# A change to a kernel

A Trainium2 kernel in raw Bass. Each change is traced through the code before it is run; then its result is given, and at the end why.

## The inputs

From the reference program:

~~~python
kernel_name = 'mk_vit_tower_cls_d1_tok_img1024_r4_28602a'
~~~

The reference program's inputs, by name, type and shape:

~~~text
x: float32 [8, 512, 256, 4]
cls_tok: float32 [1, 1, 256]
L0_tok_weight: float32 [256, 4]
L0_tok_weighted_sum: float32 [256, 256]
L0_attn_WQ: float32 [256, 256]
L0_attn_WK: float32 [256, 256]
L0_attn_WV: float32 [256, 256]
L0_attn_WO: float32 [256, 256]
L0_ffn_router_w: float32 [256, 8]
L0_ffn_router_b: float32 [8]
L0_ffn_w1: float32 [8, 256, 64]
L0_ffn_w2: float32 [8, 64, 1024]
L0_ffn_lin2_w: float32 [1024, 256]
L0_ffn_lin2_b: float32 [256]
~~~

## The kernel

This version passes the check below. Parts that the changes do not touch are left out, as marked.

~~~python
from contextlib import ExitStack
import concourse.bass as bass
from concourse import mybir
ALU = mybir.AluOpType
ACT = mybir.ActivationFunctionType
AX_X = mybir.AxisListType.X
F32 = mybir.dt.float32
BF16 = mybir.dt.bfloat16
P = 128
B, S, IN, DD = 8, 512, 256, 4
D, NH, DK = 256, 16, 16
NE, RK, F = 8, 64, 1024
NT = S // P
KX = IN * DD // P
HT = D // P
NC = NE * RK // P
NF = F // P
CHUNKS = 4 * NT
EPS = 1e-5
MASKED = -1e30
Q_PART = (0, 0, 1, 1, 0, 2)
K_PART = (0, 1, 0, 1, 2, 0)
STACK = DK * len(Q_PART)
MAX_UNITS = [(qt, h, n) for qt, n in ((0, 4), (1, 2), (2, 1), (3, 1)) for h in range(0, NH, n)]
EXP_UNITS = [[(j, 1) for j in range(4)], [(j, 1) for j in range(4)], [(0, 2), (2, 2)], [(0, 4)]]
# ... lines 26 to 56 stand in the diff
    [("ws", 0), ("ws", 1), ("wt",), ("wrep",)] + [("wtok", k) for k in range(KX)]
    + [("czt", 0), ("czt", 1), ("ck",), ("cv",)]
# ... lines 59 to 68 left out
def wait(eng, sem, value):
    if isinstance(value, int) and value <= 0:
        return
    eng.wait_ge(sem, value)
def first(b):
    return isinstance(b, int) and b == 0
# ... lines 75 to 80 left out
def units_of(c):
    n = S_EXP + sum(len(EXP_UNITS[k % NT]) for k in range(c))
    return [(n + i, j, w) for i, (j, w) in enumerate(EXP_UNITS[c % NT])]
class Steps:
    def __init__(self, eng, sem):
        self.eng, self.sem, self.base, self.n = eng, sem, 0, 0
# ... lines 87 to 96 left out
def build(nc, x, cls_tok, weight, wsum, WQ, WK, WV, WO, rw, rb, w1, w2, lw, lb, out):
    ctx = ExitStack()
    with ctx:
        def sb(name, shape, dt=F32):
            return ctx.enter_context(nc.sbuf_tensor(name, shape, dt))
        def sem(name):
            return ctx.enter_context(nc.semaphore(name))
        bank = [ctx.enter_context(nc.psum_tensor(f"bank{i}", [P, 512], F32)) for i in range(8)]
        scratch = nc.dram_tensor("qk_parts", (3, 4 * P, S), BF16, kind="Internal").ap()
        ident = sb("ident", [P, P])
        identb = sb("identb", [P, P], BF16)
        maskq = sb("maskq", [P, P], BF16)
        maskk = sb("maskk", [P, P], BF16)
# ... lines 110 to 116 stand in the diff
        wT = sb("wT", [DD, D])
        wtok = sb("wtok", [P, KX, D])
        wq = sb("wq", [P, HT, 2 * D])
# ... lines 120 to 126 stand in the diff
        bias = sb("bias", [P, D])
        vcls = sb("vcls", [P, NH, DK + 1])
        kc = sb("kc", [P, HT])
        kblk = sb("kblk", [P, HT, NH])
        xin = sb("xin", [P, 2, IN * DD])
        xT = sb("xT", [P, 4, 4 * P])
        hn = sb("hn", [P, NT, D])
        hc = sb("hc", [P, NT, D])
        x1 = sb("x1", [P, NT, D])
        x1b = sb("x1b", [P, NT, D])
        z = sb("z", [P, NT, D])
        zT = sb("zT", [P, HT, S])
        aT = sb("aT", [P, HT, S])
        stats = sb("stats", [P, NT, 6])
# ... lines 141 to 147 stand in the diff
        va = sb("va", [P, NT, NH, 2 * DK])
        cs = sb("cs", [P, NT, NH])
# ... lines 150 to 152 left out
        mT = sb("mT", [P, S], BF16)
# ... lines 154 to 156 left out
        ot = sb("ot", [P, 2, S])
# ... lines 158 to 161 left out
        lmax = sb("lmax", [P, NT])
# ... lines 163 to 167 left out
        tm = sb("tm", [P, 2, NE * RK])
        tT = sb("tT", [P, NC, S])
# ... lines 170 to 174 left out
        rest = tm
# ... lines 176 to 179 left out
        tok_w, attn_w, cls_in, ffn_in, ffn_w, last_bias = (
            sem(n) for n in ("tok_w", "attn_w", "cls_in", "ffn_in", "ffn_w", "last_bias"))
        x_full = [sem(f"x_full{i}") for i in range(2)]
        consts = sem("consts")
        dve_step = sem("dve_step")
        identb_ready, stack_set, va_set = sem("identb_ready"), sem("stack_set"), sem("va_set")
        kblk_ready, vcls_ready = sem("kblk_ready"), sem("vcls_ready")
# ... lines 187 to 193 stand in the diff
        qs_max = sem("qs_max")
        pv_used = sem("pv_used")
        pv_full, ot_ready = sem("pv_full"), sem("ot_ready")
        num_ready, at_ready = sem("num_ready"), sem("at_ready")
        x1b_ready = sem("x1b_ready")
# ... lines 199 to 201 left out
        def d_at(part, name, b):
            n = OFFSET[part][name]
            i, k = n % SLOTS, n // SLOTS
            return bank[5 + i], d_full[i], d_free[i], k if part == "pro" else b * (BODY_USES // SLOTS) + k
# ... lines 206 to 208 left out
        def written(eng, part, name, b):
            ps, full, free, k = d_at(part, name, b)
            eng.wait_ge(full, k + 1)
            return ps, free
        def taken(eng, part, name, b):
            ps, full, free, k = d_at(part, name, b)
            eng.wait_ge(free, k + 1)
        def scored(eng, n, b):
            ps, full, free, k = s_at(n, b)
            eng.wait_ge(full, k + 1)
            return ps, free
        def score_taken(eng, n, b):
            ps, full, free, k = s_at(n, b)
# ... lines 222 to 224 left out
        def _(sp):
            def load_x(b, t):
                if t >= 2:
                    written(sp, brought_up(b)[0], ("xt", t - 2, 1), brought_up(b)[1])
                elif not first(b):
                    written(sp, brought_up(b - 1)[0], ("xt", t + 2, 1), brought_up(b - 1)[1])
# ... lines 231 to 238 stand in the diff
                sp.wait_ge(scr_w, 3 * 16 * b + 48)
                for j in range(len(Q_PART)):
# ... lines 241 to 250 left out
            sp.dma_start(hc[:, 0, :], cls_tok[0].broadcast_to([P, D])).then_inc(cls_in, 16)
            load_x(0, 0)
            load_x(0, 1)
            sp.dma_start(wq[:, :, 0:D], WQ.rearrange("(k p) n -> p k n", p=P)).then_inc(attn_w, 16)
            sp.dma_start(wq[:, :, D:2 * D], WK.rearrange("(k p) n -> p k n", p=P)).then_inc(attn_w, 16)
# ... lines 256 to 262 stand in the diff
            sp.dma_start(bias[:, :], lb.rearrange("(a n) -> a n", a=1).broadcast_to([P, D])).then_inc(last_bias, 16)
            load_x(0, 2)
            load_x(0, 3)
            sp.dma_start(w2_sb[:, :, :], w2.rearrange("e r f -> (e r) f").rearrange("(c p) f -> p c f", p=P)).then_inc(ffn_w, 16)
            sp.dma_start(lw_sb[:, :, :], lw.rearrange("(c p) n -> p c n", p=P)).then_inc(ffn_w, 16)
# ... lines 268 to 288 left out
        def _(pool):
            G = nc.gpsimd
            step = Steps(pool, consts)
            step(G.memset(ident[:, :], 0.0))
# ... lines 293 to 299 stand in the diff
                                 pattern=[[P, 4], [1, P]], channel_multiplier=-4))
            step(G.affine_select(out=spread[:, :, :], in_=spread[:, :, :], compare_op=ALU.is_ge, fill=0.0, base=3,
# ... lines 302 to 323 left out
            step(G.affine_select(out=sel, in_=sel, compare_op=ALU.not_equal, fill=-1.0, base=-NH,
                            pattern=[[-1, NH]], channel_multiplier=1))
            assert step.n == CONSTS
# ... lines 327 to 335 stand in the diff
            def cls_values(b):
                pool.wait_ge(pcls_ready, b + 1)
                if first(b):
                    pool.wait_ge(vcls_ready, 2)
                wait(pool, num_ready, 4 * b)
# ... lines 341 to 344 left out
            def add_bias(part, b, j, tiles):
                taken(pool, part, ("wo", tiles - 1), b)
                wait(pool, out_stored, 16 * j)
                if first(j):
                    pool.wait_ge(last_bias, 16)
                G.tensor_tensor(x1b[:, 0:tiles, :], x1[:, 0:tiles, :],
                                bias[:, :].rearrange("p (a d) -> p a d", a=1).broadcast_to([P, tiles, D]),
# ... lines 352 to 367 stand in the diff
                turn("body", b)
            turn("last", B - 1, False)
        @block.scalar
        def _(act):
            A = nc.scalar
# ... lines 373 to 400 stand in the diff
                        wait(act, lin_full, b)
                    else:
                        act.wait_ge(g_used, (NF - 1) * b + f - 2)
                    ps, free = written(act, part, ("w2", f), b)
                    A.activation(g[:, f % 3, 0:n], ps[:, 0:n], ACT.Gelu).then_inc(free, 1)
            def exps(b, c):
                q, kt = (c - 2) // NT, (c - 2) % NT
                if kt == NT - 1:
                    wait(act, pv_full, 4 * b + q + 1)
                else:
                    wait(act, pv_used, (CHUNKS - 4) * b + (NT - 1) * q + kt + 1)
                n = S - P * (c % NT)
                for u, j, w in units_of(c):
# ... lines 414 to 423 stand in the diff
                A.activation(hc[:, :, :], hn[:, :, :], ACT.Copy).then_inc(hc_ready, 1)
            def turn(part, b, n, new=True):
                copy_h(b)
                gelus(part, b, n)
                act.wait_ge(cs_ready, b + 1)
                wait(act, ocls_ready, b)
# ... lines 430 to 450 stand in the diff
                turn("body", b, S)
            turn("last", B - 1, S, False)
            gelus("end", B, S)
        @block.vector
# ... lines 455 to 466 stand in the diff
                V.tensor_tensor(dif, even[:, :, 1], odd[:, :, 1], ALU.subtract)
                step(V.tensor_tensor(var, even[:, :, 2], odd[:, :, 2], ALU.add))
                V.tensor_scalar(mean, mean, 0.5, None, ALU.mult)
# ... lines 470 to 491 stand in the diff
                ps, free = written(dve, part, ("bt", q), b)
                group = ps[:, :].rearrange("p (t h d) -> p t h d", t=NT, h=4)
                wait(dve, at_ready, 4 * b + q)
                V.tensor_tensor(num[:, :, :, :], group[:, :, :, 0:DK + 1], ocls[:, :, 4 * q:4 * q + 4, :], ALU.add).then_inc(free, 1)
                taken(dve, part, ("bt", q), b)
                V.reciprocal(rden[:, :, :], num[:, :, :, DK]).then_inc(num_ready, 1)
                dve.wait_ge(num_ready, 4 * b + q + 1)
                o = at[:, :, 4 * DK * q:4 * DK * (q + 1)].rearrange("p t (h d) -> p t h d", h=4)
                r = rden[:, :, :].rearrange("p t (h a) -> p t h a", a=1).broadcast_to([P, NT, 4, DK])
                V.tensor_tensor(o, num[:, :, :, 0:DK], r, ALU.mult).then_inc(at_ready, 1)
            def router(part, b, j, tiles):
                ps, free = written(dve, part, ("rt",), b)
                logits = ps[:, 0:tiles * NE].rearrange("p (t e) -> p t e", e=NE)
# ... lines 505 to 512 stand in the diff
                step(V.tensor_tensor(own_lg, own_lg, over_experts(lsum), ALU.mult))
                shape = [P, tiles, NE, NE]
# ... lines 515 to 522 left out
                step(V.tensor_reduce(rank[:, 0:tiles, :], gt, AX_X, ALU.add))
# ... lines 524 to 550 stand in the diff
            def finish(b, tiles):
                dve.wait_ge(lin_full, b + 1)
                dve.wait_ge(x1b_ready, b + 1)
                for t in range(tiles):
                    V.tensor_tensor(x1b[:, t, :], bank[3 + t // 2][:, D * (t % 2):D * (t % 2 + 1)], x1b[:, t, :], ALU.add).then_inc(out_ready, 1)
            def maxima(b):
                ps, free = scored(dve, S_CLS, b)
                wait(dve, pcls_ready, b)
                V.tensor_copy(cs[:, :, :], ps[:, 0:NT * NH].rearrange("p (t h) -> p t h", h=NH)).then_inc(free, 1)
                for i, (qt, h, w) in enumerate(MAX_UNITS):
                    n = P * (qt + 1)
                    ps, free = scored(dve, S_MAX + i, b)
# ... lines 563 to 568 left out
                V.tensor_tensor(lo, top[:, :, :], hi, ALU.subtract).then_inc(mhl_ready, 1)
                dve.wait_ge(mhl_ready, b + 1)
                step(V.tensor_tensor(msum[:, :, :], hi, lo, ALU.add))
                V.tensor_tensor(cs[:, :, :], cs[:, :, :], msum[:, :, :], ALU.subtract).then_inc(cs_ready, 1)
            def max_rows(b):
# ... lines 574 to 595 stand in the diff
            V.memset(vcls[:, :, DK:DK + 1], 1.0).then_inc(vcls_ready, 1)
            V.tensor_copy(ks[STACK:P, :, :], select[STACK:P, :].rearrange("p (h a) -> p h a", a=1).broadcast_to([P - STACK, NH, S])).then_inc(stack_set, 1)
            taken(dve, "pro", ("wrep",), 0)
            for k in range(KX):
                ps, free = written(dve, "pro", ("wtok", k), 0)
# ... lines 601 to 604 left out
            ins.then_inc(kblk_ready, 1)
# ... lines 606 to 613 stand in the diff
            per = step.n - before
# ... lines 615 to 621 left out
        def _(pe):
            T = nc.tensor
            def d_bank(part, name, b):
                ps, full, free, k = d_at(part, name, b)
                wait(pe, free, k)
                return ps, full
            def s_bank(n, b):
                ps, full, free, k = s_at(n, b)
                wait(pe, free, k)
                return ps, full
            def transpose_tiles(part, name, b, src, tiles):
                for ht in range(HT):
                    ps, full = d_bank(part, (name, ht), b)
# ... lines 635 to 656 stand in the diff
                    ins = T.matmul(ps[:, 0:width], lhs(k), rhs(k), start=(k == 0), stop=(k == HT - 1))
                ins.then_inc(full, 1)
            def qk_tile(part, b, j):
                project(part, ("qk", j), b, lambda k: wq[:, k, j * P:(j + 1) * P], lambda k: zT[:, k, :], S)
            def back(part, b, q):
                pe.wait_ge(ot_ready, 4 * b + q + 1)
                ps, full = d_bank(part, ("bt", q), b)
                for t in range(NT):
                    ins = T.transpose(ps[:, t * P:(t + 1) * P], ot[:, q % 2, t * P:(t + 1) * P], ident[:, :])
                ins.then_inc(full, 1)
# ... lines 667 to 696 stand in the diff
                ps, full = d_bank(part, ("rt",), b)
# ... lines 698 to 717 stand in the diff
                    if first(b):
# ... lines 719 to 734 stand in the diff
                taken(pe, part, ("qk", 1), turn_)
                if first(b):
# ... lines 737 to 743 stand in the diff
                qt, h0, w = MAX_UNITS[i]
                n = P * (qt + 1)
                ps, full = s_bank(S_MAX + i, b)
                if i == 0:
                    pe.wait_ge(scr_r, 2 * len(Q_PART) * 16 * (b + 1))
                for j in range(w):
                    T.matmul(ps[:, j * n:(j + 1) * n], qs[0:STACK, h0 + j, qt * P:(qt + 1) * P], ks[0:STACK, h0 + j, 0:n],
                             start=True, stop=False, skip_group_check=True)
                    ins = T.matmul(ps[:, (j + 1) * n - P:(j + 1) * n], identb[:, :], maskq[:, :],
                                   start=False, stop=True, skip_group_check=True)
                ins.then_inc(full, 1)
            def turn_maxima(b):
                pe.wait_ge(mhl_ready, b + 1)
                ps, full = s_bank(S_MT, b)
                for t in range(NT):
                    ins = T.matmul(ps[STACK:P, t * P:(t + 1) * P], mhl[:, t, :], identb[:, :], start=True, stop=True)
                ins.then_inc(full, 1)
            def exp_unit(b, c, u, j, w):
                kt, n = c % NT, S - P * (c % NT)
                ps, full = s_bank(u, b)
                for i in range(w):
                    h = 4 * (c // NT) + j + i
                    T.matmul(ps[:, i * n:(i + 1) * n], ks[:, h, kt * P:(kt + 1) * P], qs[:, h, kt * P:S],
                             start=True, stop=False, skip_group_check=True)
                    ins = T.matmul(ps[:, i * n:i * n + P], identb[:, :], maskk[:, :], start=False, stop=True, skip_group_check=True)
                ins.then_inc(full, 1)
            def values(b, c):
                q, kt = c // NT, c % NT
                n = S - P * kt
                for u, _, _ in units_of(c):
                    score_taken(pe, u, b)
                if kt == 0:
                    if q < 2:
                        pe.wait_ge(out_ready, 4 * b + 1)
                    else:
                        pe.wait_ge(ot_ready, 4 * b + q - 1)
                for j in range(4):
# ... lines 781 to 815 stand in the diff
            pe.wait_ge(tok_w, 32)
# ... lines 817 to 833 left out
            transpose_tiles("pro", "czt", 0, z, 1)
# ... lines 835 to 842 left out
            project("pro", ("cv",), 0, lambda k: zT[:, k, 0:P], lambda k: wv[:, k, :], D)
# ... lines 844 to 851 stand in the diff
            with pe.Fori(1, B - 1) as b:
# ... lines 853 to 861 left out
def kernel(**inputs):
# ... lines 863 to 867 left out
    for name in INPUTS:
# ... lines 869 to 872 left out
        args.append(nc.dram_tensor("in_" + name, a.shape, mybir.dt.from_np(a.dtype), kind="ExternalInput").ap())
    args.append(nc.dram_tensor("out_h", (B, S + 1, D), F32, kind="ExternalOutput").ap())
# ... lines 875 to 877 left out
~~~

## The check

Each version is built for the chip and then run in the instruction-level simulator with its race detector on. The run must end, and the outputs must be finite and agree with the reference within bounds. A version can fail by a data race, a semaphore race, a deadlock, NaN or inf, wrong values, a read of memory that it has not written, or a refusal by the build. The simulator fills memory that was never written with NaN and refuses most reads of bytes that still belong to an earlier tile.

## Change 1, to the kernel above

~~~diff
--- before.py
+++ after.py
@@ -26,31 +26,31 @@
 N_EXP = 4 * sum(len(u) for u in EXP_UNITS)
 S_CLS, S_MAX, S_MT, S_EXP = 0, 1, 1 + len(MAX_UNITS), 2 + len(MAX_UNITS)
 S_USES = S_EXP + N_EXP
-MAX_FROM, MAX_PER_F = 2, 8
+MAX_FROM = 1
 SLOTS = 3
-CONSTS = 21
+CONSTS = 20
 def tok_uses(t):
     return [("xt", t, 0), ("xt", t, 1), ("tok", t)]
-def ffn_in_uses(tiles):
-    out = [("w1", 0)]
-    for t in range(tiles):
-        out += ([("w1", t + 1)] if t + 1 < tiles else []) + [("tt", t)]
-    return out
 def tail_uses(new, tiles):
-    out = [("zt1", 0), ("zt1", 1)] if new else []
+    def filler(*uses):
+        return list(uses) if new else []
+    out = filler(("zt1", 0), ("zt1", 1), ("qk", 0))
     out += [("bt", 3)] if tiles == NT else []
-    out += [("att", 0), ("att", 1)]
-    out += [("qk", 0), ("qk", 1)] if new else []
+    out += filler(("qk", 1)) + [("att", 0), ("att", 1)] + filler(("qk", 2))
     out += [("wo", t) for t in range(tiles)]
-    out += [("qk", 2), ("qk", 3)] + [("v", t) for t in range(NT)] if new else []
-    return out + [("zt2", 0), ("zt2", 1), ("rt",)] + ffn_in_uses(tiles)
+    out += filler(("qk", 3), ("v", 0), ("v", 1)) + [("zt2", 0), ("zt2", 1)] + filler(("v", 2)) + [("rt",)]
+    if tiles < NT:
+        return out + [("w1", 0), ("tt", 0)] + filler(("v", 3))
+    return out + [("w1", 0), ("w1", 1), ("w1", 2), ("tt", 0), ("w1", 3), ("tt", 1), ("tt", 2)] + filler(("v", 3)) + [("tt", 3)]
 def attention_uses(new):
-    out = []
-    for c in range(CHUNKS):
-        if new and c % 4 == 1:
-            out += tok_uses(c // 4)
-        if c % 4 == 2 and c > 4:
-            out.append(("bt", c // 4 - 1))
+    out = [("xt", 0, 0), ("xt", 0, 1)] if new else []
+    for q in range(4):
+        if new:
+            out.append(("tok", q))
+        if q:
+            out.append(("bt", q - 1))
+        if new and q + 1 < NT:
+            out += [("xt", q + 1, 0), ("xt", q + 1, 1)]
     return out
 W2_USES = [("w2", f) for f in range(NF)]
 PRO_ORDER = (
@@ -110,7 +110,6 @@
         spread4 = sb("spread4", [DD, P])
         headmask = sb("headmask", [P, HT, NH])
         lower = sb("lower", [P, NE, NE])
-        onerow = sb("onerow", [1, P])
         minus_half = sb("minus_half", [P, NT])
         select = sb("select", [P, NH], BF16)
         w_sb = sb("w_sb", [P, HT, DD])
@@ -120,7 +119,7 @@
         wv = sb("wv", [P, HT, D])
         wo = sb("wo", [P, HT, D])
         rw_sb = sb("rw_sb", [P, HT, NE])
-        rb_sb = sb("rb_sb", [1, NE])
+        rb_sb = sb("rb_sb", [P, NE])
         w1_sb = sb("w1_sb", [P, HT, NE * RK])
         w2_sb = sb("w2_sb", [P, NC, F])
         lw_sb = sb("lw_sb", [P, NF, D])
@@ -141,7 +140,7 @@
         mv = sb("mv", [P, 3, NT])
         veps = sb("veps", [P, NT])
         rstd = sb("rstd", [P, NT])
-        qk = sb("qk", [P, 4, S])
+        qT = sb("qT", [P, HT, S])
         parts = sb("parts", [P, 3, 4, S], BF16)
         qs = sb("qs", [P, NH, S], BF16)
         ks = sb("ks", [P, NH, S], BF16)
@@ -187,7 +186,7 @@
         hc_ready = sem("hc_ready")
         var_ready, rstd_ready = sem("var_ready"), sem("rstd_ready")
         z_ready = sem("z_ready")
-        part_ready, third_ready = sem("part_ready"), sem("third_ready")
+        first_ready, second_ready, third_ready = sem("first_ready"), sem("second_ready"), sem("third_ready")
         scr_w, scr_r = sem("scr_w"), sem("scr_r")
         mhl_ready, cs_ready, pcls_ready, ocls_ready = (
             sem(n) for n in ("mhl_ready", "cs_ready", "pcls_ready", "ocls_ready"))
@@ -231,8 +230,8 @@
                 sp.dma_start(xin[:, t % 2, :], x[b, t * P:(t + 1) * P, :]).then_inc(x_full[t % 2], 16)
             def stack(b):
                 wait(sp, scr_r, 2 * len(Q_PART) * 16 * b)
-                for p, (ready, count) in enumerate(((part_ready, 8 * b + 7), (part_ready, 8 * b + 8), (third_ready, 4 * b + 4))):
-                    sp.wait_ge(ready, count)
+                for p, ready in enumerate((first_ready, second_ready, third_ready)):
+                    sp.wait_ge(ready, 4 * b + 4)
                     sp.dma_start(scratch[p].rearrange("(a r) t -> r a t", r=P), parts[:, p, :, :]).then_inc(scr_w, 16)
                 if not first(b):
                     scored(sp, S_USES - 1, b - 1)
@@ -256,7 +255,7 @@
             sp.dma_start(wv[:, :, :], WV.rearrange("(k p) n -> p k n", p=P)).then_inc(attn_w, 16)
             sp.dma_start(wo[:, :, :], WO.rearrange("(k p) n -> p k n", p=P)).then_inc(attn_w, 16)
             sp.dma_start(rw_sb[:, :, :], rw.rearrange("(k p) n -> p k n", p=P)).then_inc(ffn_in, 16)
-            sp.dma_start(rb_sb[:, :], rb.rearrange("(a n) -> a n", a=1)).then_inc(ffn_in, 16)
+            sp.dma_start(rb_sb[:, :], rb.rearrange("(a n) -> a n", a=1).broadcast_to([P, NE])).then_inc(ffn_in, 16)
             for k in range(HT):
                 sp.dma_start(w1_sb[:, k, :].rearrange("p (e r) -> p e r", r=RK),
                              w1[:, k * P:(k + 1) * P, :].rearrange("e p r -> p e r")).then_inc(ffn_in, 16)
@@ -293,7 +292,6 @@
             step(G.affine_select(out=ident[:, :], in_=ident[:, :], compare_op=ALU.not_equal, fill=1.0, base=0,
                             pattern=[[-1, P]], channel_multiplier=1))
             step(G.memset(minus_half[:, :], -0.5))
-            step(G.memset(onerow[:, :], 1.0))
             step(G.memset(spread[:, :, :], 1.0))
             step(G.memset(spread4[:, :], 0.0))
             step(G.affine_select(out=spread[:, :, :], in_=spread[:, :, :], compare_op=ALU.is_ge, fill=0.0, base=0,
@@ -327,9 +325,9 @@
             def rsqrt(n, tiles):
                 pool.wait_ge(var_ready, n + 1)
                 G.tensor_tensor(rstd[:, 0:tiles], veps[:, 0:tiles], minus_half[:, 0:tiles], ALU.pow).then_inc(rstd_ready, 1)
-            def third_parts(b):
-                for j in range(4):
-                    pool.wait_ge(part_ready, 8 * b + 2 * j + 2)
+            def third_parts(b, tiles):
+                for j in tiles:
+                    pool.wait_ge(second_ready, 4 * b + j + 1)
                     if j == 0:
                         wait(pool, scr_w, 48 * b)
                     G.tensor_tensor(parts[:, 2, j, :], rest[:, j % 2, :], parts[:, 1, j, :], ALU.subtract).then_inc(third_ready, 1)
@@ -352,16 +350,18 @@
                                 ALU.add).then_inc(x1b_ready, 1)
             rsqrt(0, 1)
             rsqrt(1, NT)
+            third_parts(0, (0, 1))
             rsqrt(2, 1)
-            third_parts(0)
+            third_parts(0, (2, 3))
             add_bias("pro", 0, 0, 1)
             def turn(part, b, new=True):
                 cls_values(b)
                 if new:
                     rsqrt(2 * b + 3, NT)
+                    third_parts(b + 1, (0, 1))
                 rsqrt(2 * b + 4 if new else 2 * b + 3, NT)
                 if new:
-                    third_parts(b + 1)
+                    third_parts(b + 1, (2, 3))
                 add_bias(part, b, b + 1, NT)
             turn("body", 0)
             with pool.Fori(1, B - 1) as b:
@@ -373,28 +373,41 @@
             def copy(part, name, b, dst, src):
                 ps, free = written(act, part, name, b)
                 A.activation(dst, src(ps), ACT.Copy).then_inc(free, 1)
-            def tok(part, b, t):
-                copy(part, ("xt", t, 0), b, xT[:, 2 * (t % 2), :], lambda ps: ps[:, :])
-                copy(part, ("tok", t), b, hn[:, t, :], lambda ps: ps[:, 0:D])
-            def transposed(part, name, b, dst, tiles):
-                for ht in range(HT):
-                    copy(part, (name, ht), b, dst[:, ht, 0:tiles * P], lambda ps: ps[:, 0:tiles * P])
-            def tail(part, b, j, new, tiles):
-                if new:
-                    transposed(part, "zt1", b, zT, NT)
-                transposed(part, "att", b, aT, tiles)
-                if new:
-                    for i in range(4):
-                        copy(part, ("qk", i), b, qk[:, i, :], lambda ps: ps[:, :])
+            def first_part(part, b, nb, i):
+                if i == 0:
+                    wait(act, scr_w, 48 * nb)
+                ps, free = written(act, part, ("qk", i), b)
+                if i < HT:
+                    A.activation(qT[:, i, :], ps[:, :], ACT.Copy)
+                A.activation(parts[:, 0, i, :], ps[:, :], ACT.Copy).then_inc(first_ready, 1)
+            def v_tile(part, b, t):
+                copy(part, ("v", t), b, va[:, t, :, 0:DK], lambda ps: ps[:, 0:D].rearrange("p (h d) -> p h d", d=DK))
+            def tT_tile(part, b, t):
+                copy(part, ("tt", t), b, tT[:, :, t * P:(t + 1) * P], lambda ps: ps[:, :].rearrange("p (c n) -> p c n", c=NC))
+            def tail(part, b, nb, new, tiles):
+                if new:
+                    copy(part, ("zt1", 0), b, zT[:, 0, :], lambda ps: ps[:, :])
+                    first_part(part, b, nb, 0)
+                    first_part(part, b, nb, 1)
+                copy(part, ("att", 0), b, aT[:, 0, 0:tiles * P], lambda ps: ps[:, 0:tiles * P])
+                if new:
+                    first_part(part, b, nb, 2)
+                    first_part(part, b, nb, 3)
                     if part == "pro":
                         act.wait_ge(va_set, 1)
-                    for t in range(NT):
-                        copy(part, ("v", t), b, va[:, t, :, 0:DK], lambda ps: ps[:, 0:D].rearrange("p (h d) -> p h d", d=DK))
-                transposed(part, "zt2", b, zT, tiles)
+                    v_tile(part, b, 0)
+                    v_tile(part, b, 1)
+                copy(part, ("zt2", 0), b, aT[:, 0, 0:tiles * P], lambda ps: ps[:, 0:tiles * P])
+                if new:
+                    v_tile(part, b, 2)
                 taken(act, part, ("rt",), b)
                 A.activation(lg[:, 0:tiles, :], lg[:, 0:tiles, :], ACT.Exp).then_inc(lexp, 1)
-                for t in range(tiles):
-                    copy(part, ("tt", t), b, tT[:, :, t * P:(t + 1) * P], lambda ps: ps[:, :].rearrange("p (c n) -> p c n", c=NC))
+                for t in range(min(tiles, NT - 1)):
+                    tT_tile(part, b, t)
+                if new:
+                    v_tile(part, b, 3)
+                if tiles == NT:
+                    tT_tile(part, b, NT - 1)
             def gelus(part, b, n):
                 for f in range(NF):
                     if f < 3:
@@ -414,10 +427,6 @@
                     ps, free = scored(act, u, b)
                     A.activation(pt[:, c % 2, j:j + w, 0:n], ps[:, 0:w * n].rearrange("p (h n) -> p h n", h=w),
                                  ACT.Exp, scale=DK ** -0.5).then_inc(free, 1)
-            def take_group(b, q):
-                act.wait_ge(pv_full, 4 * b + q + 1)
-                wait(act, num_ready, 4 * b + q - 1)
-                A.activation(ot[:, q % 2, :], bank[3 + q % 2][:, :], ACT.Copy).then_inc(ot_ready, 1)
             def copy_h(b):
                 part, turn_ = tail_of(b)
                 taken(act, part, ("wo", 0 if first(b) else NT - 1), turn_)
@@ -430,21 +439,15 @@
                 A.activation(pcls[:, :, :], cs[:, :, :], ACT.Exp, scale=DK ** -0.5).then_inc(pcls_ready, 1)
                 for c in range(CHUNKS):
                     exps(b, c)
-                    if new and c % 4 == 1:
-                        tok(part, b, c // 4)
-                    if c % 4 == 0 and c:
-                        take_group(b, c // 4 - 1)
-                take_group(b, 3)
                 tail(part, b, b + 1, new, NT)
             for i in range(HT):
                 copy("pro", ("ws", i), 0, wsT[:, i, :], lambda ps: ps[:, 0:D])
             copy("pro", ("wt",), 0, wT[:, :], lambda ps: ps[0:DD, 0:D])
             copy("pro", ("wrep",), 0, wrep, lambda ps: ps[:, 0:D])
-            transposed("pro", "czt", 0, zT, 1)
+            for ht in range(HT):
+                copy("pro", ("czt", ht), 0, zT[:, ht, 0:P], lambda ps: ps[:, 0:P])
             copy("pro", ("ck",), 0, kc[:, :], lambda ps: ps[:, 0:HT * P].rearrange("p (a n) -> p a n", n=P)[:, :, 0])
             copy("pro", ("cv",), 0, vcls[:, :, 0:DK], lambda ps: ps[:, 0:D].rearrange("p (h d) -> p h d", d=DK))
-            for t in range(NT):
-                tok("pro", 0, t)
             tail("pro", 0, 0, True, 1)
             turn("body", 0, P)
             with act.Fori(1, B - 1) as b:
@@ -455,12 +458,7 @@
         def _(dve):
             V = nc.vector
             step = Steps(dve, dve_step)
-            def layer_norm(n, src, tiles, arrived=None):
-                for t in range(tiles):
-                    if arrived:
-                        arrived(t)
-                    ins = V.bn_stats(stats[:, t, :], src[:, t, :])
-                step(ins)
+            def layer_norm(n, src, tiles, meanwhile=None):
                 even, odd = stats[:, 0:tiles, 0:3], stats[:, 0:tiles, 3:6]
                 mean, dif, var = mv[:, 0, 0:tiles], mv[:, 1, 0:tiles], mv[:, 2, 0:tiles]
                 V.tensor_tensor(mean, even[:, :, 1], odd[:, :, 1], ALU.add)
@@ -470,22 +468,33 @@
                 V.tensor_scalar(var, var, 1.0 / D, EPS, ALU.mult, ALU.add)
                 step(V.scalar_tensor_tensor(out=dif, in0=dif, scalar=0.25, in1=dif, op0=ALU.mult, op1=ALU.mult))
                 V.tensor_tensor(veps[:, 0:tiles], var, dif, ALU.add).then_inc(var_ready, 1)
+                if meanwhile:
+                    meanwhile()
                 dve.wait_ge(rstd_ready, n + 1)
                 for t in range(tiles):
                     ins = V.tensor_scalar(z[:, t, :], src[:, t, :], mv[:, 0, t:t + 1], rstd[:, t:t + 1], ALU.subtract, ALU.mult)
                 ins.then_inc(z_ready, 1)
-            def tok(part, b, t):
-                ps, free = written(dve, part, ("xt", t, 1), b)
-                V.tensor_copy(xT[:, 2 * (t % 2) + 1, :], ps[:, :]).then_inc(free, 1)
+            def copy(part, name, b, dst, src):
+                ps, free = written(dve, part, name, b)
+                V.tensor_copy(dst, src(ps)).then_inc(free, 1)
+            def take_x(part, b, t, half):
+                copy(part, ("xt", t, half), b, xT[:, 2 * (t % 2) + half, :], lambda ps: ps[:, :])
+            def take_h(part, b, t):
+                if part != "pro" and t == 0:
+                    dve.wait_ge(hc_ready, b + 1)
+                copy(part, ("tok", t), b, hn[:, t, :], lambda ps: ps[:, 0:D])
+                taken(dve, part, ("tok", t), b)
+                step(V.bn_stats(stats[:, t, :], hn[:, t, :]))
             def split(part, b, nb, j):
+                dve.wait_ge(first_ready, 4 * nb + j + 1)
+                wait(dve, third_ready, 4 * nb + j - 1)
+                ps, free = written(dve, part, ("qk", j), b)
+                V.tensor_tensor(rest[:, j % 2, :], ps[:, :], parts[:, 0, j, :], ALU.subtract).then_inc(free, 1)
                 taken(dve, part, ("qk", j), b)
-                if j == 0:
-                    wait(dve, scr_w, 48 * nb)
-                V.tensor_copy(parts[:, 0, j, :], qk[:, j, :]).then_inc(part_ready, 1)
-                dve.wait_ge(part_ready, 8 * nb + 2 * j + 1)
-                wait(dve, third_ready, 4 * nb + j - 1)
-                step(V.tensor_tensor(rest[:, j % 2, :], qk[:, j, :], parts[:, 0, j, :], ALU.subtract))
-                V.tensor_copy(parts[:, 1, j, :], rest[:, j % 2, :]).then_inc(part_ready, 1)
+                V.tensor_copy(parts[:, 1, j, :], rest[:, j % 2, :]).then_inc(second_ready, 1)
+            def take_group(b, q):
+                dve.wait_ge(pv_full, 4 * b + q + 1)
+                V.tensor_copy(ot[:, q % 2, :], bank[3 + q % 2][:, :]).then_inc(ot_ready, 1)
             def normalise(part, b, q):
                 if q == 0:
                     dve.wait_ge(ocls_ready, b + 1)
@@ -505,8 +514,12 @@
                 own_lg = lg[:, 0:tiles, :]
                 def over_experts(a):
                     return a[:, 0:tiles].rearrange("p (t a) -> p t a", a=1).broadcast_to([P, tiles, NE])
-                step(V.tensor_reduce(lmax[:, 0:tiles], logits, AX_X, ALU.max))
-                V.tensor_tensor(own_lg, logits, over_experts(lmax), ALU.subtract).then_inc(free, 1)
+                bias_lg = rb_sb[:, :].rearrange("p (a e) -> p a e", a=1).broadcast_to([P, tiles, NE])
+                if first(j):
+                    dve.wait_ge(ffn_in, 64)
+                step(V.tensor_tensor(own_lg, logits, bias_lg, ALU.add))
+                step(V.tensor_reduce(lmax[:, 0:tiles], own_lg, AX_X, ALU.max))
+                V.tensor_tensor(own_lg, own_lg, over_experts(lmax), ALU.subtract).then_inc(free, 1)
                 dve.wait_ge(lexp, j + 1)
                 step(V.tensor_reduce(lsum[:, 0:tiles], own_lg, AX_X, ALU.add))
                 step(V.reciprocal(lsum[:, 0:tiles], lsum[:, 0:tiles]))
@@ -524,27 +537,36 @@
                 step(V.scalar_tensor_tensor(out=mw[:, 0:tiles, :], in0=rank[:, 0:tiles, :], scalar=2.0,
                                             in1=own_lg, op0=ALU.is_lt, op1=ALU.mult))
             def tail(part, b, j, new, tiles):
+                if new:
+                    copy(part, ("zt1", 1), b, zT[:, 1, :], lambda ps: ps[:, :])
+                if tiles == NT:
+                    take_group(b, 3)
+                if new:
+                    split(part, b, j, 0)
                 if tiles == NT:
                     normalise(part, b, 3)
                 if new:
-                    split(part, b, j, 0)
                     split(part, b, j, 1)
+                copy(part, ("att", 1), b, aT[:, 1, 0:tiles * P], lambda ps: ps[:, 0:tiles * P])
                 for t in range(tiles):
                     if part != "pro" and t == 0:
                         dve.wait_ge(hc_ready, b + 1)
                         dve.wait_ge(x1b_ready, b + 1)
                     ps, free = written(dve, part, ("wo", t), b)
                     V.tensor_tensor(x1[:, t, :], ps[:, 0:D], hc[:, t, :], ALU.add).then_inc(free, 1)
-                if new:
-                    written(dve, part, ("zt1", 1), b)
+                    taken(dve, part, ("wo", t), b)
+                    step(V.bn_stats(stats[:, t, :], x1[:, t, :]))
                 n = {"pro": 2, "last": 2 * B + 1}[part] if part != "body" else 2 * b + 4
-                layer_norm(n, x1, tiles, lambda t: taken(dve, part, ("wo", t), b))
-                if new:
-                    split(part, b, j, 2)
+                layer_norm(n, x1, tiles, (lambda: split(part, b, j, 2)) if new else None)
+                if new:
                     split(part, b, j, 3)
+                copy(part, ("zt2", 1), b, aT[:, 1, 0:tiles * P], lambda ps: ps[:, 0:tiles * P])
+                if new:
                     dve.wait_ge(third_ready, 4 * j + 4)
                 router(part, b, j, tiles)
                 for t in range(tiles):
+                    if t >= 2:
+                        written(dve, part, ("tt", t - 2), b)
                     ps, free = written(dve, part, ("w1", t), b)
                     V.tensor_tensor(tm[:, t % 2, :].rearrange("p (e r) -> p e r", r=RK), ps[:, :].rearrange("p (e r) -> p e r", r=RK),
                                     mw[:, t, :].rearrange("p (e a) -> p e a", a=1).broadcast_to([P, NE, RK]), ALU.mult).then_inc(free, 1)
@@ -574,22 +596,33 @@
                 ps, free = scored(dve, S_MT, b)
                 V.tensor_copy(mT[STACK:P, :], ps[STACK:P, :]).then_inc(free, 1)
                 score_taken(dve, S_MT, b)
-                V.tensor_copy(qs[STACK:P, :, :], mT[STACK:P, :].rearrange("p (a t) -> p a t", a=1).broadcast_to([P - STACK, NH, S])).then_inc(qs_max, 1)
+                for q in range(4):
+                    V.tensor_copy(qs[STACK:P, 4 * q:4 * q + 4, :],
+                                  mT[STACK:P, :].rearrange("p (a t) -> p a t", a=1).broadcast_to([P - STACK, 4, S])).then_inc(qs_max, 1)
             def turn(part, b, tiles, new=True):
                 maxima(b)
                 max_rows(b)
+                if new:
+                    take_x(part, b, 0, 0)
+                    take_x(part, b, 0, 1)
                 finish(b, tiles)
-                for c in range(CHUNKS):
-                    if new and c % 4 == 1:
-                        tok(part, b, c // 4)
-                    if c % 4 == 2 and c > 4:
-                        normalise(part, b, c // 4 - 1)
-                if new:
-                    layer_norm(2 * b + 3, hn, NT, lambda t: taken(dve, part, ("tok", t), b))
+                for q in range(4):
+                    if q:
+                        take_group(b, q - 1)
+                    if new:
+                        take_h(part, b, q)
+                    if q:
+                        normalise(part, b, q - 1)
+                    if new and q + 1 < NT:
+                        take_x(part, b, q + 1, 0)
+                        take_x(part, b, q + 1, 1)
+                if new:
+                    layer_norm(2 * b + 3, hn, NT)
                 tail(part, b, b + 1, new, NT)
             dve.wait_ge(consts, CONSTS)
             V.tensor_copy(identb[:, :], ident[:, :]).then_inc(identb_ready, 1)
             dve.wait_ge(cls_in, 16)
+            step(V.bn_stats(stats[:, 0, :], hc[:, 0, :]))
             layer_norm(0, hc, 1)
             V.memset(va[:, :, :, DK:DK + 1], 1.0)
             V.memset(va[:, :, :, DK + 1:2 * DK], 0.0).then_inc(va_set, 1)
@@ -606,8 +639,10 @@
             taken(dve, "pro", ("cv",), 0)
             V.tensor_copy(at[:, 0, :].rearrange("p (h d) -> p h d", d=DK), vcls[:, :, 0:DK]).then_inc(vcls_ready, 1)
             for t in range(NT):
-                tok("pro", 0, t)
-            layer_norm(1, hn, NT, lambda t: taken(dve, "pro", ("tok", t), 0))
+                take_x("pro", 0, t, 0)
+                take_x("pro", 0, t, 1)
+                take_h("pro", 0, t)
+            layer_norm(1, hn, NT)
             tail("pro", 0, 0, True, 1)
             before = step.n
             turn("body", 0, 1)
@@ -635,22 +670,25 @@
                     for t in range(tiles):
                         ins = T.transpose(ps[:, t * P:(t + 1) * P], src[:, t, ht * P:(ht + 1) * P], ident[:, :])
                     ins.then_inc(full, 1)
-            def xt(part, b, t):
+            def xt(part, b, t, half):
                 nb = 0 if part == "pro" else b + 1
-                pe.wait_ge(x_full[t % 2], 32 * nb + 16 * (t // 2) + 16)
-                for half in range(2):
-                    ps, full = d_bank(part, ("xt", t, half), b)
-                    for k in range(4):
-                        ins = T.transpose(ps[:, k * P:(k + 1) * P], xin[:, t % 2, (4 * half + k) * P:(4 * half + k + 1) * P], ident[:, :])
+                if half == 0:
+                    pe.wait_ge(x_full[t % 2], 32 * nb + 16 * (t // 2) + 16)
+                ps, full = d_bank(part, ("xt", t, half), b)
+                for k in range(4):
+                    ins = T.transpose(ps[:, k * P:(k + 1) * P], xin[:, t % 2, (4 * half + k) * P:(4 * half + k + 1) * P], ident[:, :])
+                ins.then_inc(full, 1)
+            def tok(part, b, t, half):
+                taken(pe, part, ("xt", t, half), b)
+                if half == 0:
+                    ps, full = d_bank(part, ("tok", t), b)
+                else:
+                    ps, full, _, _ = d_at(part, ("tok", t), b)
+                for k in range(4):
+                    ins = T.matmul(ps[:, 0:D], xT[:, 2 * (t % 2) + half, k * P:(k + 1) * P], wtok[:, 4 * half + k, :],
+                                   start=(half == 0 and k == 0), stop=(half == 1 and k == 3), skip_group_check=True)
+                if half == 1:
                     ins.then_inc(full, 1)
-            def tok(part, b, t):
-                taken(pe, part, ("xt", t, 0), b)
-                taken(pe, part, ("xt", t, 1), b)
-                ps, full = d_bank(part, ("tok", t), b)
-                for k in range(KX):
-                    ins = T.matmul(ps[:, 0:D], xT[:, 2 * (t % 2) + k // 4, (k % 4) * P:(k % 4 + 1) * P], wtok[:, k, :],
-                                   start=(k == 0), stop=(k == KX - 1))
-                ins.then_inc(full, 1)
             def project(part, name, b, lhs, rhs, width):
                 ps, full = d_bank(part, name, b)
                 for k in range(HT):
@@ -667,30 +705,45 @@
             def both(part, name, b):
                 taken(pe, part, (name, 0), b)
                 taken(pe, part, (name, 1), b)
+            def v_tile(part, b, t):
+                project(part, ("v", t), b, lambda k: zT[:, k, t * P:(t + 1) * P], lambda k: wv[:, k, :], D)
+            def weighted(part, b, t):
+                taken(pe, part, ("w1", t), b)
+                ps, full = d_bank(part, ("tt", t), b)
+                for c in range(NC):
+                    ins = T.transpose(ps[:, c * P:(c + 1) * P], tm[:, t % 2, c * P:(c + 1) * P], ident[:, :])
+                ins.then_inc(full, 1)
             def tail(part, b, new, tiles):
                 if new:
                     pe.wait_ge(z_ready, 2 if part == "pro" else 2 * b + 4)
                     transpose_tiles(part, "zt1", b, z, NT)
                 if tiles == NT:
+                    values(b, CHUNKS - 1)
+                if new:
+                    both(part, "zt1", b)
+                    qk_tile(part, b, 0)
+                if tiles == NT:
                     back(part, b, 3)
+                if new:
+                    qk_tile(part, b, 1)
+                if tiles == NT:
                     pe.wait_ge(at_ready, 4 * b + 4)
                 else:
                     pe.wait_ge(vcls_ready, 2)
                 transpose_tiles(part, "att", b, at, tiles)
                 if new:
-                    both(part, "zt1", b)
-                    qk_tile(part, b, 0)
-                    qk_tile(part, b, 1)
+                    qk_tile(part, b, 2)
                 both(part, "att", b)
                 for t in range(tiles):
                     project(part, ("wo", t), b, lambda k: aT[:, k, t * P:(t + 1) * P], lambda k: wo[:, k, :], D)
                 if new:
-                    qk_tile(part, b, 2)
                     qk_tile(part, b, 3)
-                    for t in range(NT):
-                        project(part, ("v", t), b, lambda k: zT[:, k, t * P:(t + 1) * P], lambda k: wv[:, k, :], D)
+                    v_tile(part, b, 0)
+                    v_tile(part, b, 1)
                 pe.wait_ge(z_ready, 2 * b + 5 if part == "body" else {"pro": 3, "last": 2 * B + 2}[part])
                 transpose_tiles(part, "zt2", b, z, tiles)
+                if new:
+                    v_tile(part, b, 2)
                 both(part, "zt2", b)
                 if part == "pro":
                     pe.wait_ge(ffn_in, 64)
@@ -698,20 +751,21 @@
                 for t in range(tiles):
                     o = ps[:, t * NE:(t + 1) * NE]
                     for k in range(HT):
-                        T.matmul(o, zT[:, k, t * P:(t + 1) * P], rw_sb[:, k, :], start=(k == 0), stop=False)
-                    ins = T.matmul(o, onerow[:, :], rb_sb[:, :], start=False, stop=True)
-                ins.then_inc(full, 1)
-                for use in ffn_in_uses(tiles):
-                    t = use[1]
-                    if use[0] == "w1":
-                        project(part, use, b, lambda k: zT[:, k, t * P:(t + 1) * P], lambda k: w1_sb[:, k, :], NE * RK)
-                    else:
-                        taken(pe, part, ("w1", t), b)
-                        ps, full = d_bank(part, use, b)
-                        for c in range(NC):
-                            ins = T.transpose(ps[:, c * P:(c + 1) * P], tm[:, t % 2, c * P:(c + 1) * P], ident[:, :])
-                        ins.then_inc(full, 1)
-            def ffn_mid(part, b, f, n):
+                        ins = T.matmul(o, aT[:, k, t * P:(t + 1) * P], rw_sb[:, k, :], start=(k == 0), stop=(k == HT - 1))
+                ins.then_inc(full, 1)
+                for t in range(min(tiles, NT - 1)):
+                    project(part, ("w1", t), b, lambda k: aT[:, k, t * P:(t + 1) * P], lambda k: w1_sb[:, k, :], NE * RK)
+                weighted(part, b, 0)
+                if tiles == NT:
+                    t = NT - 1
+                    project(part, ("w1", t), b, lambda k: aT[:, k, t * P:(t + 1) * P], lambda k: w1_sb[:, k, :], NE * RK)
+                    weighted(part, b, 1)
+                    weighted(part, b, 2)
+                if new:
+                    v_tile(part, b, 3)
+                if tiles == NT:
+                    weighted(part, b, 3)
+            def ffn_mid(part, b, f, n, between=lambda: None):
                 if f == 0:
                     for t in range(n // P):
                         taken(pe, tail_of(b)[0], ("tt", t), tail_of(b)[1])
@@ -719,16 +773,23 @@
                         pe.wait_ge(ffn_w, 32)
                 ps, full = d_bank(part, ("w2", f), b)
                 for c in range(NC):
-                    ins = T.matmul(ps[:, 0:n], w2_sb[:, c, f * P:(f + 1) * P], tT[:, c, 0:n], start=(c == 0), stop=(c == NC - 1))
-                ins.then_inc(full, 1)
-            def ffn_out(part, b, f, n):
+                    ins = T.matmul(ps[:, 0:n], w2_sb[:, c, f * P:(f + 1) * P], tT[:, c, 0:n], start=(c == 0), stop=(c == NC - 1),
+                                   skip_group_check=True)
+                    if c < NC - 1:
+                        between()
+                ins.then_inc(full, 1)
+                between()
+            def ffn_out(part, b, f, n, between=lambda: None):
                 taken(pe, part, ("w2", f), b)
                 if f == 0:
                     wait(pe, ot_ready, 4 * b)
                 for t in range(n // P):
                     ins = T.matmul(bank[3 + t // 2][:, D * (t % 2):D * (t % 2 + 1)], g[:, f % 3, t * P:(t + 1) * P], lw_sb[:, f, :],
                                    start=(f == 0 and t % 2 == 0), stop=(f == NF - 1), skip_group_check=True)
+                    if t < n // P - 1:
+                        between()
                 ins.then_inc(g_used if f < NF - 1 else lin_full, 1)
+                between()
             def cls_scores(b):
                 ps, full = s_bank(S_CLS, b)
                 part, turn_ = brought_up(b)
@@ -737,7 +798,7 @@
                     pe.wait_ge(kblk_ready, 1)
                 for qt in range(NT):
                     for ht in range(HT):
-                        ins = T.matmul(ps[:, qt * NH:(qt + 1) * NH], qk[:, ht, qt * P:(qt + 1) * P], kblk[:, ht, :],
+                        ins = T.matmul(ps[:, qt * NH:(qt + 1) * NH], qT[:, ht, qt * P:(qt + 1) * P], kblk[:, ht, :],
                                        start=(ht == 0), stop=(ht == HT - 1))
                 ins.then_inc(full, 1)
             def max_unit(b, i):
@@ -781,35 +842,60 @@
                     ins = T.matmul(bank[3 + q % 2][32 * j:32 * j + 32, P * kt:S], va[:, kt, 4 * q + j, :], pt[:, c % 2, j, 0:n],
                                    start=(kt == 0), stop=(kt == NT - 1), skip_group_check=True)
                 ins.then_inc(pv_full if kt == NT - 1 else pv_used, 1)
+            def attend_group(part, b, q, new):
+                c = NT * q
+                pe.wait_ge(qs_max, 4 * b + q + 1)
+                units = [[lambda c=c, u=u: exp_unit(b, c, *u) for u in units_of(c)] for c in range(c, c + NT)]
+                units[0][0]()
+                units[0][1]()
+                if q:
+                    values(b, c - 1)
+                if new:
+                    tok(part, b, q, 0)
+                units[0][2]()
+                if new:
+                    tok(part, b, q, 1)
+                units[0][3]()
+                units[1][0]()
+                values(b, c)
+                units[1][1]()
+                if q:
+                    back(part, b, q - 1)
+                units[1][2]()
+                if new and q + 1 < NT:
+                    xt(part, b, q + 1, 0)
+                units[1][3]()
+                units[2][0]()
+                values(b, c + 1)
+                if new and q + 1 < NT:
+                    xt(part, b, q + 1, 1)
+                units[2][1]()
+                units[3][0]()
+                values(b, c + 2)
             def turn(part, b, n, new=True):
-                done = 0
-                for f in range(NF):
-                    ffn_mid(part, b, f, n)
-                    if f:
-                        ffn_out(part, b, f - 1, n)
+                units = iter(range(len(MAX_UNITS)))
+                def one_unit():
+                    for i in units:
+                        max_unit(b, i)
+                        break
+                for f in range(NF - 1):
+                    between = one_unit if f >= MAX_FROM else lambda: None
                     if f == MAX_FROM:
                         cls_scores(b)
-                    if f >= MAX_FROM:
-                        for i in range(done, min(done + MAX_PER_F, len(MAX_UNITS))):
-                            max_unit(b, i)
-                        done += MAX_PER_F
+                    ffn_mid(part, b, f, n, between)
+                    if f:
+                        ffn_out(part, b, f - 1, n, between)
+                for i in units:
+                    max_unit(b, i)
+                ffn_mid(part, b, NF - 1, n)
+                ffn_out(part, b, NF - 2, n)
+                turn_maxima(b)
+                if new:
+                    xt(part, b, 0, 0)
+                    xt(part, b, 0, 1)
                 ffn_out(part, b, NF - 1, n)
-                turn_maxima(b)
-                if new:
-                    xt(part, b, 0)
-                pe.wait_ge(qs_max, b + 1)
-                for c in range(CHUNKS):
-                    for u, j, w in units_of(c):
-                        exp_unit(b, c, u, j, w)
-                    if c:
-                        values(b, c - 1)
-                    if new and c % 4 == 1:
-                        if c > 1:
-                            xt(part, b, c // 4)
-                        tok(part, b, c // 4)
-                    if c % 4 == 2 and c > 4:
-                        back(part, b, c // 4 - 1)
-                values(b, CHUNKS - 1)
+                for q in range(4):
+                    attend_group(part, b, q, new)
                 tail(part, b, new, NT)
             pe.wait_ge(consts, CONSTS)
             pe.wait_ge(identb_ready, 1)
@@ -844,8 +930,10 @@
             for i in range(KX):
                 taken(pe, "pro", ("wtok", i), 0)
             for t in range(NT):
-                xt("pro", 0, t)
-                tok("pro", 0, t)
+                for half in range(2):
+                    xt("pro", 0, t, half)
+                for half in range(2):
+                    tok("pro", 0, t, half)
             tail("pro", 0, True, 1)
             pe.wait_ge(stack_set, 1)
             turn("body", 0, P)
~~~

### Trace

1. The hunks, in order.
 - Constants: `MAX_FROM = 1`, `CONSTS = 20`. `tail_uses` and `attention_uses` get a new order of D uses over banks 5 to 7 (`SLOTS = 3`).
 - Tensors: `onerow` dropped, `rb_sb` becomes [P, NE], `qk` becomes `qT` [P, HT, S].
 - Semaphores: `part_ready` becomes `first_ready` and `second_ready`.
 - SP: `stack` waits 4b+4 on three semaphores; the `rb` load is broadcast.
 - Pool: one memset removed; `third_parts` done in two halves.
 - ACT: `first_part` writes `qT` and `parts[:,0]`; `hn`, `ot`, `xT` and half of `zT`/`aT` move to DVE; `zt2` goes to `aT`.
 - DVE: `take_x`, `take_h`, `take_group`; `split` reads PSUM; `layer_norm` gets `meanwhile`; the router adds the bias; `tm` reuse gets a wait; four `qs_max` increments.
 - PE: `xt` and `tok` by halves, tail reordered, bias matmul removed, `max_unit` interleaved with the FFN, `attend_group`.

2. Constants and bias. One `step(G.memset(onerow...))` goes, so 21 becomes 20. `rb_sb` is loaded through a partition broadcast, the form that `bias` uses. `ffn_in` still gets rw, rb and two w1 loads, 64 in all. DVE waits `ffn_in, 64` for integer `j == 0`, before the first `bias_lg` read. Each router write of `own_lg` that a DVE op reads next is inside `step`. Closed.

3. Length of the order. A full body has 8 `w2`, 15 attention uses (8 xt, 4 tok, 3 bt) and 28 tail uses (2 zt1, 4 qk, 1 bt, 2 att, 4 wo, 4 v, 2 zt2, 1 rt, 4 w1, 4 tt). That is 51 = 17·3, so `BODY_USES // SLOTS` stays exact.

4. Does the PE issue in that order? Attention: `xt(0,0)`, `xt(0,1)`, then per q: tok q, `back(q-1)`, the two halves of xt q+1. Tail: zt1 twice, qk0, bt3, qk1, att twice, qk2, wo0..3, qk3, v0, v1, zt2 twice, v2, rt, w1 0..2, tt0, w1 3, tt1, tt2, v3, tt3. Both agree with the lists. The order is consistent; the question left is who frees each slot.

5. `tok` in halves. Half 0 starts with `start=True` in a D bank, half 1 ends with the increment, and the work between them writes score banks only. `take_x` rewrites `xT[2*(t%2)+half]` after the full of xt t, which the PE issues behind tok t-2; matmuls complete in program order, as the Trainium skill's TensorE page states. Closed.

6. `hn` by DVE. `take_h` waits `hc_ready, b + 1` at t == 0, so ACT's copy of the old `hn` is finished. `copy_h` reads the new `hn` after `taken` of a `wo`, a free that DVE posts later than its `hn` copies. Closed.

7. Q/K parts. ACT reads the qk bank, then increments `first_ready`. DVE's `split` waits `dve.wait_ge(first_ready, 4 * nb + j + 1)` before reading the same bank, so no bank collision. `first_part` never increments `free`; the sole release of a qk slot is `V.tensor_tensor(rest..., ALU.subtract).then_inc(free, 1)`. `cls_scores` waits for qk 1, behind the `qT` writes. No race, but qk releases now depend on where DVE places its splits.

8. Prologue tail (tiles = 1). Relative order: zt1 0, zt1 1, qk0, qk1, att0, att1, qk2, wo0, qk3, v0. qk1 needs zt1 0 (ACT), att0 needs zt1 1 (DVE), att1 needs qk0 (split 0), qk2 needs qk1 (split 1), wo0 needs att0, qk3 needs att1. v0 needs qk2, freed by the split 2 that follows the only wo. DVE gets there: wo0 is already written. The prologue runs through.

9. Attention and FFN in turn 0. MAX_UNITS has 4+8+16+16 = 44 entries; `one_unit` fires 5 times in each of 6 trips for n = P, and `for i in units` issues the other 14. `take_x(0, ...)` precedes `finish`, and the PE issues those xt before the last `ffn_out`. Whether SP has loaded x for b+1 by then rests on SP lines that are left out. Group q: xt, tok and bt frees come from DVE in the order take_group q-1, take_h q, normalise q-1, take_x q+1, the same order in which the PE writes them. No cycle on the printed lines.

10. Body tail (tiles = 4, new). With m for zt1 0: zt1 1 m+1, qk0 m+2, bt3 m+3, qk1 m+4, att0 m+5, att1 m+6, qk2 m+7, wo0 m+8, wo1 m+9, wo2 m+10, wo3 m+11, qk3 m+12. `i = n % SLOTS` puts m+7 and m+10 in one bank, and `wait(pe, free, k)` makes each use wait for the use three before it.
 - bt3 needs zt1 0 (ACT). qk1 needs zt1 1 (DVE copy). att0 needs qk0: DVE split 0. att1 needs bt3: `normalise(3)`. qk2 needs qk1: split 1. All come before the wo loop.
 - wo0 needs att0: ACT copies it. wo1 needs att1: DVE copies it just before the wo loop.
 - wo2 needs qk2 released. Who does that?

11. Release of qk2. The DVE tail runs `for t in range(tiles)` with `written(dve, part, ("wo", t), b)` for t = 0, 1, 2, 3. Only after that comes `layer_norm(n, x1, tiles, (lambda: split(part, b, j, 2)) if new else None)`, and within it the split runs after `var_ready`. At t = 2 DVE waits for the full of wo2. The PE, in order, is held in `d_bank` for wo2 on the free of qk2. That free is posted only by DVE's `split(..., 2)`, which lies behind t = 2 and t = 3. DVE waits for PE and PE waits for DVE.

12. Can another increment let the PE through? The free count needed is k, one for each earlier use of that slot, qk2's included. Each use is released once, and none after qk2 in that bank is written yet. ACT's `first_part(2)` raises only `first_ready`, and Pool's third part 2 waits for `second_ready` from the same split. The lines that build `OFFSET` are left out, but BODY_USES is 51 and `d_at` uses the positions in `tail_uses`; an alignment shift leaves the distance of 3 unchanged. The cycle stands on every schedule.

13. Remaining places.
 - `tm` reuse waits `("tt", t - 2)`, issued by the PE before w1 3 or right after it; tt1 needs w1 2, tt2 needs tt0, v3 needs w1 3, tt3 needs tt1, all reachable.
 - `aT` for zt2 is written after the wo projections on the PE.
 - `z` is rewritten after DVE's copy of zt1 1.
 - `ot[:, q % 2]` is rewritten after `normalise(q-2)` saw its bt.
 - `rest` is guarded by `third_ready`.
 No race found.

14. Weighing. The first body turn's tail must stop: wo2 waits for the bank of qk2, whose only release stands behind DVE's wait for wo2. The prologue has one wo tile and escapes. Nothing earlier on the printed lines fails, so the forecast is a deadlock in turn 0.

Verdict before the run: it deadlocks (chance of passing: 4 in 100).

### Result

The version deadlocked.

~~~text
DeadlockException: Deadlock detected!
simulate(): machine quiescent with 56 timeline(s) still parked — deadlock:
  core 0 I-103: parked on SemWait { wait: SyncWait { sync_type: semaphore, id: 131, ant_name: Some("first_ready"), wait_mode: sem_ge_imm, wait_value: Some(8), wait_reg: None }, receive_overhead_ns: 0 }
  core 0 I-1435: parked on SemWait { wait: SyncWait { sync_type: semaphore, id: 107, ant_name: Some("d_full1"), wait_mode: sem_ge_imm, wait_value: Some(27), wait_reg: None }, receive_overhead_ns: 7 }
  core 0 I-303: parked on SemWait { wait: SyncWait { sync_type: semaphore, id: 128, ant_name: Some("var_ready"), wait_mode: sem_ge_imm, wait_value: Some(5), wait_reg: None }, receive_overhead_ns: 35 }
  core 0 I-3103: parked on SemWait { wait: SyncWait { sync_type: semaphore, id: 110, ant_name: Some("d_free1"), wait_mode: sem_ge_imm, wait_value: Some(26), wait_reg: None }, receive_overhead_ns: 29 }
[cut]
~~~

## Trying a fix

Step 11 found it. `d_free1` at 26 is the PE's wait before wo2; `d_full1` at 27 is DVE's for wo2. `first_ready` 8 (SP's `stack`) and `var_ready` 5 (Pool's `rsqrt`) follow. The message is cut. Split 2 must precede DVE's wo loop; split 3 can fill `meanwhile`.

~~~diff
--- before.py
+++ after.py
@@ -549,4 +549,6 @@
                     split(part, b, j, 1)
                 copy(part, ("att", 1), b, aT[:, 1, 0:tiles * P], lambda ps: ps[:, 0:tiles * P])
+                if new:
+                    split(part, b, j, 2)
                 for t in range(tiles):
                     if part != "pro" and t == 0:
@@ -558,7 +560,5 @@
                     step(V.bn_stats(stats[:, t, :], x1[:, t, :]))
                 n = {"pro": 2, "last": 2 * B + 1}[part] if part != "body" else 2 * b + 4
-                layer_norm(n, x1, tiles, (lambda: split(part, b, j, 2)) if new else None)
-                if new:
-                    split(part, b, j, 3)
+                layer_norm(n, x1, tiles, (lambda: split(part, b, j, 3)) if new else None)
                 copy(part, ("zt2", 1), b, aT[:, 1, 0:tiles * P], lambda ps: ps[:, 0:tiles * P])
                 if new:
~~~

The PE issues qk2 before wo0, ACT copies it without waiting for DVE's wo loop, and Pool's third part 0 needs only split 0 and split 1. So split 2 can run before the loop and frees wo2's slot. Split 3 needs qk3, whose slot wo1 frees, and third part 1, which Pool does before the second `rsqrt`. Semaphore counts stay the same. The remaining risk is a fault in later turns that the deadlock hid. Chance of passing: 80 in 100.

The patched version passed the check.

The run confirms that the patch cures the cycle; the patched version was not run on a chip. Neither hunk was tested alone. The `wo` adds now follow split 2. "must precede" is too strong: before t = 2 would do. "needs only split 0 and split 1" is false: third part 0 waits for `second_ready` of split 0, `scr_w`, and stands behind `rsqrt`. In the prologue att1, not wo1, frees qk3's slot.

## Why change 1 failed

The deciding rule is in the code: a slot's next use waits for all earlier releases through `wait(pe, free, k)`, and each queue waits in program order. Before the change `tail_uses` put qk2 and qk3 behind every `wo`, so splits 2 and 3 could follow DVE's `wo` loop. These are real semaphore waits, so a chip would hang as well.

The trace in hindsight. Steps 10 and 11 decided it. Recounted, 51 = 17·3 uses per body turn, 44 maximum units (in turn 0, 30 interleaved and 14 after) and the tail positions m to m+12 all hold.

The result settles step 12's doubt over the left-out `OFFSET` lines. The prologue takes 16 + 12 + 18 = 46 uses and wo2 follows 8 + 15 + 10 = 33 more, so without padding it is use 79, counted from 0 (the rest of `PRO_ORDER` is left out and is taken here as four `tok_uses` and a one-tile tail): 79 % 3 = 1 and k = 26, which gives exactly the printed 26 and 27. It also bears out step 8, since the prologue finished, and step 9, whose SP loading lines were left out, since turn 0 reached its tail. The first run tested the race closures of steps 5, 6, 7 and 13 only up to its stop; the patched version passed with those lines unchanged.

To carry over. When bank releases move to another engine or the order of uses changes in a rotating slot scheme, find for each use the earlier use of the same slot (three places back here), and check that its release does not stand, directly or through another engine, behind a wait for the new use or for one issued after it. Do this for the full tile count too, since the one-tile prologue here escaped.
